# A change to a kernel

A Trainium2 kernel in Tile for eight cores. Each change is traced through the code before it is run; then its result is given, and at the end why.

## The inputs

From the reference program:

~~~python
kernel_name = 'mk_adaln_ffn_d1_seqx_r8_eb8bde'
~~~

The reference program's inputs, by name, type and shape, before any split over the cores:

~~~text
x: bfloat16 [128, 32, 256]
cond_2048: bfloat16 [128, 256]
L0_cond_W_ih: bfloat16 [256, 768]
L0_cond_W_hh: bfloat16 [256, 768]
L0_cond_b_ih: bfloat16 [768]
L0_cond_b_hh: bfloat16 [768]
L0_ffn_w_gate_up: bfloat16 [2048, 256]
L0_ffn_w_proj: bfloat16 [256, 1024]
~~~

## The kernel

This version passes the check below.

~~~python
import concourse.bass as bass
import concourse.tile as tile
from concourse import mybir
F32 = mybir.dt.float32
BF = mybir.dt.bfloat16
ACTF = mybir.ActivationFunctionType
ALU = mybir.AluOpType
ET = mybir.EngineType
B, T, D, H = 16, 32, 256, 1024
CORES = ("core_a", "core_b", "hbm")
def input_shard_spec():
    return {
        "x": (CORES, None, None),
        "cond_2048": (CORES, None),
        "L0_ffn_w_gate_up": (CORES, None),
        "L0_ffn_w_proj": (None, CORES),
    }
def kernel(tc, ins, outs):
    nc = tc.nc
    x, cond = ins["x"], ins["cond_2048"]
    w_ih, w_hh = ins["L0_cond_W_ih"], ins["L0_cond_W_hh"]
    b_ih, b_hh = ins["L0_cond_b_ih"], ins["L0_cond_b_hh"]
    w_gu, w_pj = ins["L0_ffn_w_gate_up"], ins["L0_ffn_w_proj"]
    out = outs[0]
    group = [list(range(8))]
    with (
        tc.sbuf_pool(name="const", bufs=1) as cp,
        tc.sbuf_pool(name="work", bufs=3) as wp,
        tc.psum_pool(name="psum", bufs=2) as pp,
    ):
        ident = cp.tile([128, 128], BF, name="ident")
        xt = [cp.tile([128, 256], BF, name=f"xt{c}") for c in range(4)]
        xtail = {}
        wih = cp.tile([128, 2, 768], BF, name="wih")
        whh = cp.tile([128, 2, 768], BF, name="whh")
        ct = cp.tile([B, 256], BF, name="ct")
        bias = cp.tile([12, 128], BF, name="bias")
        wn = cp.tile([128, 12, 64], BF, name="wn")
        x2 = [cp.tile([128, 2, 128], BF, name=f"x2_{c}") for c in range(4)]
        x4 = [cp.tile([128, 2, 128], BF, name=f"x4_{c}") for c in range(4)]
        hT = cp.tile([128, 2, T * B], BF, name="hT")
        h0 = cp.tile([128, 2, B], BF, name="h0")
        H0 = cp.tile([128, 2, B], BF, name="H0")
        wsend = cp.tile([128, 768], BF, name="wsend")
        every = cp.tile([128, 8, 768], BF, name="every")
        tr = [cp.tile([128, 2, B, 2], F32, name=f"tr{i}") for i in range(2)]
        selz = cp.tile([12, 6], BF, name="selz")
        sel4 = cp.tile([12, 6], BF, name="sel4")
        selR = cp.tile([12, 2, B], BF, name="selR")
        selZ = cp.tile([12, 2, B], BF, name="selZ")
        selN = cp.tile([12, 2, B, 2], BF, name="selN")
        ones = cp.tile([128, 1], BF, name="ones")
        mhalf = cp.tile([128, 1], F32, name="mhalf")
        warm = cp.tile([128, 8], F32, name="warm")
        pieces = [(0, 8, 1), (8, 8, 1), (16, 8, 1), (24, 4, 2), (28, 2, 4), (30, 2, 4)]
        recv = [cp.tile([n * B, 8, 256], BF, name=f"recv{i}") for i, (_, n, _) in enumerate(pieces)]
        def xsrc(t0, n):
            return x[:, t0 : t0 + n, :].rearrange("b t d -> t b d")
        nc.sync.dma_start(out=xt[0][:], in_=xsrc(0, 8))
        nc.scalar.dma_start(out=ct[:], in_=cond[:, :])
        nc.sync.dma_start(out=wih[:], in_=w_ih[:, :].rearrange("(k p) n -> p k n", p=128))
        nc.scalar.dma_start(out=bias[0:6, :], in_=b_ih[:].rearrange("(m p) -> m p", p=128))
        nc.scalar.dma_start(out=bias[6:12, :], in_=b_hh[:].rearrange("(m p) -> m p", p=128))
        nc.sync.dma_start(out=whh[:], in_=w_hh[:, :].rearrange("(k p) n -> p k n", p=128))
        nc.scalar.dma_start(
            out=wn[:, 0:8, :].rearrange("p (a g) e -> p a (g e)", a=2),
            in_=w_gu[:, :].rearrange("(a p) d -> p a d", p=128),
        )
        nc.sync.dma_start(
            out=wn[:, 8:12, :].rearrange("p (a g) e -> p a (g e)", a=2),
            in_=w_pj[:, :].rearrange("(a p) h -> p a h", p=128),
        )
        for c in range(1, 4):
            nc.sync.dma_start(out=xt[c][:], in_=xsrc(8 * c, 8))
        for i, (t0, n, _) in enumerate(pieces):
            if n == 8:
                xtail[i] = xt[t0 // 8]
            else:
                xtail[i] = cp.tile([n * B, 256], BF, name=f"xtail{i}")
                nc.sync.dma_start(out=xtail[i][:], in_=xsrc(t0, n))
        nc.gpsimd.memset(ident[:], 0.0)
        nc.gpsimd.affine_select(
            out=ident[:], in_=ident[:], compare_op=ALU.not_equal, fill=1.0,
            base=0, pattern=[[-1, 128]], channel_multiplier=1,
        )
        nc.vector.memset(warm[:], 0.0)
        nc.scalar.activation(out=warm[:], in_=warm[:], func=ACTF.Silu)
        for i in range(2):
            nc.vector.memset(tr[i][:], 0.0)
        nc.vector.memset(ones[:], 1.0)
        nc.vector.memset(mhalf[:], -0.5)
        nc.gpsimd.memset(selz[:], 0.0)
        nc.gpsimd.affine_select(
            out=selz[:], in_=selz[:], compare_op=ALU.not_equal, fill=2.0,
            base=-6, pattern=[[-1, 6]], channel_multiplier=1,
        )
        nc.gpsimd.affine_select(
            out=sel4[:], in_=selz[:], compare_op=ALU.not_equal, fill=4.0,
            base=0, pattern=[[-1, 6]], channel_multiplier=1,
        )
        nc.gpsimd.tensor_copy(
            out=selN[:, :, :, 0], in_=selz[:, 4:6].unsqueeze(2).to_broadcast([12, 2, B])
        )
        nc.gpsimd.tensor_copy(
            out=selN[:, :, :, 1], in_=sel4[:, 4:6].unsqueeze(2).to_broadcast([12, 2, B])
        )
        nc.gpsimd.affine_select(
            out=selz[:], in_=selz[:], compare_op=ALU.not_equal, fill=2.0,
            base=0, pattern=[[-1, 6]], channel_multiplier=1,
        )
        nc.gpsimd.tensor_copy(
            out=selR[:], in_=selz[:, 0:2].unsqueeze(2).to_broadcast([12, 2, B])
        )
        nc.gpsimd.tensor_copy(
            out=selZ[:], in_=selz[:, 2:4].unsqueeze(2).to_broadcast([12, 2, B])
        )
        with (
            tc.collective(
                replica_groups=group,
                shared_outs=[every[:]] + [r[:] for r in recv],
                sems=1 + len(pieces),
            ) as cc,
            tc.manual_schedule(engines={ET.PE, ET.Activation, ET.DVE, ET.Pool}),
        ):
            mm = nc.tensor.matmul
            def x_transpose(c):
                p = pp.tile([128, 2, 128], BF, name="g")
                for k in range(2):
                    nc.tensor.transpose(p[:, k, :], xt[c][:, k * 128 : (k + 1) * 128], ident[:])
                return p
            def x_copy(c, p):
                nc.scalar.mul(out=x2[c][:], in_=p[:], mul=2.0)
                nc.vector.tensor_scalar_mul(x4[c][:], p[:], 4.0)
            Rt, Zt, Nt = {}, {}, {}
            def gi_items(c):
                items = []
                def openR():
                    Rt[c // 2] = pp.tile([128, 16, 2, B], F32, name="r")
                    mm(Rt[c // 2][:], lhsT=bias[:], rhs=selR[:].unsqueeze(1).to_broadcast([12, 16, 2, B]),
                       start=True, stop=False, skip_group_check=True)
                def openZ():
                    Zt[c // 2] = pp.tile([128, 16, 2, B], F32, name="z")
                    mm(Zt[c // 2][:], lhsT=bias[:], rhs=selZ[:].unsqueeze(1).to_broadcast([12, 16, 2, B]),
                       start=True, stop=False, skip_group_check=True)
                def openN():
                    Nt[c] = pp.tile([128, 8, 2, B, 2], F32, name="n")
                    mm(Nt[c][:].rearrange("p t m b s -> p t (m b s)"), lhsT=bias[:],
                       rhs=selN[:].rearrange("p m b s -> p (m b s)").unsqueeze(1).to_broadcast([12, 8, 64]),
                       start=True, stop=False, skip_group_check=True)
                ts = slice(8 * (c % 2), 8 * (c % 2) + 8)
                def one(g, m, k):
                    lhsT = wih[:, k, g * 256 + m * 128 : g * 256 + m * 128 + 128]
                    if g == 2:
                        mm(Nt[c][:, :, m, :, 1], lhsT=lhsT, rhs=x4[c][:, k, :].rearrange("p (t b) -> p t b", b=B),
                           start=False, stop=False, skip_group_check=True)
                    else:
                        dst = (Rt if g == 0 else Zt)[c // 2]
                        mm(dst[:, ts, m, :], lhsT=lhsT, rhs=x2[c][:, k, :].rearrange("p (t b) -> p t b", b=B),
                           start=False, stop=False, skip_group_check=True)
                if c % 2 == 0:
                    items.append((512, openR))
                for m in range(2):
                    for k in range(2):
                        items.append((128, lambda m=m, k=k: one(0, m, k)))
                items.append((512, openN))
                for m in range(2):
                    for k in range(2):
                        items.append((128, lambda m=m, k=k: one(2, m, k)))
                if c % 2 == 0:
                    items.append((512, openZ))
                for m in range(2):
                    for k in range(2):
                        items.append((128, lambda m=m, k=k: one(1, m, k)))
                return items
            def wblk(g, m, k):
                return whh[:, k, g * 256 + m * 128 : g * 256 + m * 128 + 128]
            def hr(t, v):
                for m in range(2):
                    for k in range(2):
                        mm(Rt[t // 16][:, t % 16, m, :], lhsT=wblk(0, m, k), rhs=v[:, k, :],
                           start=False, stop=False, skip_group_check=True)
            def hz(t, v):
                for m in range(2):
                    for k in range(2):
                        mm(Zt[t // 16][:, t % 16, m, :], lhsT=wblk(1, m, k), rhs=v[:, k, :],
                           start=False, stop=False, skip_group_check=True)
            def hn(t, v):
                for m in range(2):
                    for k in range(2):
                        mm(Nt[t // 8][:, t % 8, m, :, :], lhsT=wblk(2, m, k),
                           rhs=v[:, k, :].unsqueeze(2).to_broadcast([128, B, 2]),
                           start=False, stop=False, skip_group_check=True)
            pe_q, act_q, dve_q, pool_q = [], [], [], []
            hm, sq, po = {}, {}, {}
            def unit(i, j0):
                t0, n, nj = pieces[i]
                nt = n * B
                tok = slice(t0 * B, t0 * B + nt)
                if j0 == 0:
                    hm[i] = cp.tile([128, 8, nt], BF, name=f"hm{i}")
                    sq[i] = cp.tile([128, 8, nt], BF, name=f"sq{i}")
                g = pp.tile([128, 2, nj, nt], F32, name="g")
                first = True
                for s in range(2):
                    for a in range(nj):
                        j = j0 + a
                        for k in range(2):
                            o = k * 256 + (j % 2) * 128
                            mm(g[:, s, a, :], lhsT=every[:, 4 * s + j // 2, o : o + 128], rhs=hT[:, k, tok],
                               start=first, stop=False, skip_group_check=True)
                            first = False
                def b():
                    sl = wp.tile([128, nj, nt], BF, name="sl")
                    nc.scalar.activation(out=sl[:], in_=g[:, 0], func=ACTF.Silu)
                    def c():
                        hj = hm[i][:, j0 : j0 + nj, :]
                        nc.vector.tensor_mul(hj, sl[:], g[:, 1])
                        live[0] -= 1
                        def d():
                            nc.gpsimd.tensor_mul(sq[i][:, j0 : j0 + nj, :], hj, hj)
                            if j0 + nj == 8:
                                for j in range(0, 8, 2):
                                    pe_q.append((560, lambda j=j: proj(i, j), j == 0))
                        pool_q.append(d)
                    dve_q.append(c)
                act_q.append(b)
            def proj(i, j0):
                t0, n, _ = pieces[i]
                nt = n * B
                if j0 == 0:
                    po[i] = pp.tile([128, 257], F32, name="g")
                p = po[i]
                for j in (j0, j0 + 1):
                    mm(p[:nt, 0:256], lhsT=hm[i][:, j, :], rhs=every[:, j, 512:768],
                       start=j == 0, stop=False, skip_group_check=True)
                    mm(p[:nt, 256:257], lhsT=sq[i][:, j, :], rhs=ones[:], start=False, stop=False, skip_group_check=True)
                if j0 == 6:
                    def e():
                        ms = wp.tile([128, 1], F32, name="ms")
                        nc.vector.tensor_scalar(out=ms[:nt], in0=p[:nt, 256:257], scalar1=1.0 / H,
                                                scalar2=1.1920928955078125e-07, op0=ALU.mult, op1=ALU.add)
                        inv = wp.tile([128, 1], F32, name="inv")
                        def pw():
                            nc.gpsimd.tensor_tensor(out=inv[:nt], in0=ms[:nt], in1=mhalf[:nt], op=ALU.pow)
                            def f():
                                ot = wp.tile([128, 256], BF, name="ot")
                                nc.vector.scalar_tensor_tensor(out=ot[:nt], in0=p[:nt, 0:256], scalar=inv[:nt],
                                                               in1=xtail[i][:nt], op0=ALU.mult, op1=ALU.add)
                                live[0] -= 1
                                pool_q.append(lambda: send(i, ot))
                            dve_q.append(f)
                        pool_q.append(pw)
                    dve_q.append(e)
            def send(i, ot):
                t0, n, _ = pieces[i]
                nt = n * B
                inc = cc.remote_dma_broadcast_einops(recv[i][:], ot[:nt], remote_sem=cc.sems[1 + i], repeat="R p f -> S p R f")
                cc.wait_inc(cc.sems[1 + i], 16, acquire=[recv[i][:]])
                for r in range(8):
                    nc.sync.dma_start(
                        out=out[r * B : (r + 1) * B, t0 : t0 + n, :].rearrange("b t d -> t b d"),
                        in_=recv[i][:, r, :],
                    )
            live = [0]
            def run_pe(budget):
                while pe_q and budget > 0:
                    cost, f, need = pe_q[0]
                    if need and live[0] >= 2:
                        break
                    pe_q.pop(0)
                    live[0] += need
                    f()
                    budget -= max(cost, 1)
            def flush(q, n=99):
                for _ in range(min(n, len(q))):
                    q.pop(0)()
            def quant():
                asum = cp.tile([128, 12], F32, name="asum")
                sc = cp.tile([128, 12], BF, name="scl")
                hf = cp.tile([128, 12], F32, name="hf")
                m1 = cp.tile([128, 12, 64], BF, name="m1")
                m2 = cp.tile([128, 12, 64], BF, name="m2")
                wq = cp.tile([128, 12, 64], BF, name="wq")
                nc.vector.tensor_reduce(out=asum[:], in_=wn[:], axis=mybir.AxisListType.X, op=ALU.add,
                                        apply_absolute_value=True)
                nc.vector.tensor_scalar(out=sc[:], in0=asum[:], scalar1=1.0 / 64, scalar2=1e-8, op0=ALU.mult, op1=ALU.max)
                nc.vector.tensor_scalar_mul(hf[:], sc[:], 0.5)
                hb = hf[:].unsqueeze(2).to_broadcast([128, 12, 64])
                sb = sc[:].unsqueeze(2).to_broadcast([128, 12, 64])
                nc.vector.tensor_tensor(out=m1[:], in0=wn[:], in1=hb, op=ALU.is_gt)
                nc.vector.scalar_tensor_tensor(out=m2[:], in0=wn[:], scalar=-1.0, in1=hb, op0=ALU.mult, op1=ALU.is_gt)
                nc.gpsimd.tensor_tensor(out=m1[:], in0=m1[:], in1=m2[:], op=ALU.subtract)
                nc.gpsimd.tensor_tensor(out=wq[:], in0=m1[:], in1=sb, op=ALU.mult)
                return wq
            def quant_transpose(wq):
                p = pp.tile([128, 768], BF, name="g")
                w = wq[:].rearrange("p g e -> p (g e)")
                for k in range(2):
                    for a in range(2):
                        nc.tensor.transpose(p[:, k * 256 + a * 128 : k * 256 + a * 128 + 128],
                                            w[:, a * 256 + k * 128 : a * 256 + k * 128 + 128], ident[:])
                for a in range(2):
                    nc.tensor.transpose(p[:, 512 + a * 128 : 640 + a * 128], w[:, 512 + a * 128 : 640 + a * 128], ident[:])
                def cp1():
                    nc.scalar.copy(wsend[:, 0:384], p[:, 0:384])
                    nc.scalar.copy(wsend[:, 384:768], p[:, 384:768])
                act_q.append(cp1)
            def wgather():
                cc.remote_dma_broadcast_einops(every[:], wsend[:], remote_sem=cc.sems[0], repeat="R p f -> S p R f")
                cc.wait_inc(cc.sems[0], 16, acquire=[every[:]])
            p0 = x_transpose(0)
            x_copy(0, p0)
            pc = pp.tile([128, 2, B], BF, name="g")
            for k in range(2):
                nc.tensor.transpose(pc[:, k, :], ct[:, k * 128 : (k + 1) * 128], ident[:B, :B])
            nc.scalar.mul(out=H0[:], in_=pc[:], mul=2.0)
            nc.vector.tensor_copy(h0[:], pc[:])
            for _, f in gi_items(0):
                f()
            wq = quant()
            h_prev = h0[:]
            u = v = None
            for t in range(T):
                if t == 0:
                    hr(0, H0)
                    hn(0, H0)
                    hz(0, H0)
                else:
                    hr(t, u)
                    hn(t, u)
                    hz(t, Hs)
                nc.scalar.activation(out=tr[t % 2][:, :, :, 1], in_=Rt[t // 16][:, t % 16], func=ACTF.Tanh, scale=0.25)
                flush(dve_q, 1)
                flush(pool_q)
                s = wp.tile([128, 64], F32, name="s")
                nc.vector.tensor_tensor_scan(
                    out=s[:], data0=tr[t % 2][:].rearrange("p m b s -> p (m b s)"),
                    data1=Nt[t // 8][:, t % 8].rearrange("p m b s -> p (m b s)"),
                    initial=0.0, op0=ALU.mult, op1=ALU.add)
                tz = wp.tile([128, 2, B], F32, name="tz")
                nc.scalar.activation(out=tz[:], in_=Zt[t // 16][:, t % 16], func=ACTF.Tanh, scale=0.25)
                v = wp.tile([128, 2, B], BF, name="v")
                nc.vector.scalar_tensor_tensor(out=v[:], in0=tz[:], scalar=1.0, in1=h_prev, op0=ALU.add, op1=ALU.mult)
                n_ = wp.tile([128, 2, B], F32, name="n_")
                nc.scalar.activation(
                    out=n_[:], in_=s[:].rearrange("p (m b s) -> p m b s", m=2, s=2)[:, :, :, 1], func=ACTF.Tanh, scale=0.25)
                u = wp.tile([128, 2, B], BF, name="u")
                nc.vector.scalar_tensor_tensor(out=u[:], in0=tz[:], scalar=1.0, in1=n_[:], op0=ALU.subtract, op1=ALU.mult,
                                               reverse0=True)
                if t == 0:
                    for c in range(1, 4):
                        x_copy(c, x_transpose(c))
                if t == 2:
                    quant_transpose(wq)
                if t == 3:
                    pool_q.append(wgather)
                if t % 8 == 0 and t + 8 < T:
                    pe_q[0:0] = [(c_, f_, False) for c_, f_ in gi_items(t // 8 + 1)]
                for i, (t0, n, nj) in enumerate(pieces):
                    if t == max(t0 + n, 9):
                        for j0 in range(0, 8, nj):
                            pe_q.append((4 * nj * max(32, n * B), lambda i=i, j0=j0: unit(i, j0), True))
                run_pe(800)
                flush(act_q)
                if t + 1 < T:
                    hr(t + 1, v)
                    hn(t + 1, v)
                Hs = wp.tile([128, 2, B], BF, name="Hs")
                nc.vector.tensor_add(Hs[:], u[:], v[:])
                hdst = hT[:, :, t * B : (t + 1) * B]
                nc.gpsimd.tensor_scalar_mul(hdst, Hs[:], 0.5)
                h_prev = hdst
            i = len(pieces) - 1
            for j0 in range(0, 8, pieces[i][2]):
                pe_q.append((0, lambda i=i, j0=j0: unit(i, j0), True))
            while pe_q or act_q or dve_q or pool_q:
                flush(dve_q)
                flush(pool_q)
                run_pe(1)
                run_pe(1)
                flush(act_q)
~~~

## The check

Each version is built for the chip and then run in the instruction-level simulator with its race detector on. The run must end, and the outputs must be finite and agree with the reference within bounds. A version can fail by a data race, a semaphore race, a deadlock, NaN or inf, wrong values, a read of memory that it has not written, or a refusal by the build. The simulator fills memory that was never written with NaN and refuses most reads of bytes that still belong to an earlier tile. Tile gives a tile its slot at its first write; tiles of one tag take their slots in the order in which the code first writes them, while other ready work may be reordered; a deadlock over slots is found when the kernel is built. The race detector takes semaphore waits and drains, with what follows from them, as order. Queue order serves between TensorE's matmuls and transposes, except in the row-tile case below; on another engine it does not order a compute instruction's write after an earlier compute instruction's read, whatever the distance. It also counts as data races, when nothing orders them, two engines on one PSUM bank and 32-partition quadrant, reads included; two matmuls from different row tiles of one tiling mode into one bank and quadrant; and two Pool instructions in which different Q7 cores both read or both write the same 16 partitions, the cores being counted from each operand's start partition. A wait on an engine's compute instruction covers its earlier compute instructions. Most reads of SBUF or PSUM bytes last written under another tensor's name are refused, padding included.

## Change 1, to the kernel above

~~~diff
--- before.py
+++ after.py
@@ -52,17 +52,18 @@
         ones = cp.tile([128, 1], BF, name="ones")
         mhalf = cp.tile([128, 1], F32, name="mhalf")
         warm = cp.tile([128, 8], F32, name="warm")
-        pieces = [(0, 8, 1), (8, 8, 1), (16, 8, 1), (24, 4, 2), (28, 2, 4), (30, 2, 4)]
-        recv = [cp.tile([n * B, 8, 256], BF, name=f"recv{i}") for i, (_, n, _) in enumerate(pieces)]
+        pieces = [(4 * i, 4, 4) for i in range(7)] + [(28, 2, 8), (30, 1, 8), (31, 1, 4)]
+        groups = [(0, 8), (8, 8), (16, 8), (24, 6), (30, 2)]
+        recv = [cp.tile([128, n, 256], BF, name=f"recv{i}") for i, (_, n) in enumerate(groups)]
         def xsrc(t0, n):
             return x[:, t0 : t0 + n, :].rearrange("b t d -> t b d")
         nc.sync.dma_start(out=xt[0][:], in_=xsrc(0, 8))
-        nc.scalar.dma_start(out=ct[:], in_=cond[:, :])
-        nc.sync.dma_start(out=wih[:], in_=w_ih[:, :].rearrange("(k p) n -> p k n", p=128))
         nc.scalar.dma_start(out=bias[0:6, :], in_=b_ih[:].rearrange("(m p) -> m p", p=128))
         nc.scalar.dma_start(out=bias[6:12, :], in_=b_hh[:].rearrange("(m p) -> m p", p=128))
+        nc.sync.dma_start(out=wih[:], in_=w_ih[:, :].rearrange("(k p) n -> p k n", p=128))
+        nc.scalar.dma_start(out=ct[:], in_=cond[:, :])
         nc.sync.dma_start(out=whh[:], in_=w_hh[:, :].rearrange("(k p) n -> p k n", p=128))
-        nc.scalar.dma_start(
+        nc.sync.dma_start(
             out=wn[:, 0:8, :].rearrange("p (a g) e -> p a (g e)", a=2),
             in_=w_gu[:, :].rearrange("(a p) d -> p a d", p=128),
         )
@@ -72,7 +73,7 @@
         )
         for c in range(1, 4):
             nc.sync.dma_start(out=xt[c][:], in_=xsrc(8 * c, 8))
-        for i, (t0, n, _) in enumerate(pieces):
+        for i, (t0, n) in enumerate(groups):
             if n == 8:
                 xtail[i] = xt[t0 // 8]
             else:
@@ -118,7 +119,7 @@
             tc.collective(
                 replica_groups=group,
                 shared_outs=[every[:]] + [r[:] for r in recv],
-                sems=1 + len(pieces),
+                sems=1 + len(groups),
             ) as cc,
             tc.manual_schedule(engines={ET.PE, ET.Activation, ET.DVE, ET.Pool}),
         ):
@@ -129,7 +130,10 @@
                     nc.tensor.transpose(p[:, k, :], xt[c][:, k * 128 : (k + 1) * 128], ident[:])
                 return p
             def x_copy(c, p):
-                nc.scalar.mul(out=x2[c][:], in_=p[:], mul=2.0)
+                if c:
+                    nc.scalar.mul(out=x2[c][:], in_=p[:], mul=2.0)
+                else:
+                    nc.vector.tensor_scalar_mul(x2[c][:], p[:], 2.0)
                 nc.vector.tensor_scalar_mul(x4[c][:], p[:], 4.0)
             Rt, Zt, Nt = {}, {}, {}
             def gi_items(c):
@@ -190,51 +194,61 @@
                         mm(Nt[t // 8][:, t % 8, m, :, :], lhsT=wblk(2, m, k),
                            rhs=v[:, k, :].unsqueeze(2).to_broadcast([128, B, 2]),
                            start=False, stop=False, skip_group_check=True)
-            pe_q, act_q, dve_q, pool_q = [], [], [], []
-            hm, sq, po = {}, {}, {}
+            pe_q, gi_q, act_q, dve_q, pool_q = [], [], [], [], []
+            hm = [cp.tile([128, 8, n * B], BF, name=f"hm{i}") for i, (_, n) in enumerate(groups)]
+            sq = [cp.tile([128, 8, n * B], BF, name=f"sq{i}") for i, (_, n) in enumerate(groups)]
+            todo = [8 * n for _, n in groups]
+            live = [0]
             def unit(i, j0):
                 t0, n, nj = pieces[i]
                 nt = n * B
-                tok = slice(t0 * B, t0 * B + nt)
-                if j0 == 0:
-                    hm[i] = cp.tile([128, 8, nt], BF, name=f"hm{i}")
-                    sq[i] = cp.tile([128, 8, nt], BF, name=f"sq{i}")
+                last = t0 == T - 1
+                gr = [q for q, (g0, gn) in enumerate(groups) if g0 <= t0 < g0 + gn][0]
+                off = (t0 - groups[gr][0]) * B
                 g = pp.tile([128, 2, nj, nt], F32, name="g")
                 first = True
-                for s in range(2):
-                    for a in range(nj):
-                        j = j0 + a
+                for a in range(nj):
+                    j = j0 + a
+                    for s in range(2):
                         for k in range(2):
                             o = k * 256 + (j % 2) * 128
-                            mm(g[:, s, a, :], lhsT=every[:, 4 * s + j // 2, o : o + 128], rhs=hT[:, k, tok],
+                            rhs = Hlast[0][:, k, :] if last else hT[:, k, t0 * B : t0 * B + nt]
+                            mm(g[:, s, a, :], lhsT=every[:, 4 * s + j // 2, o : o + 128], rhs=rhs,
                                start=first, stop=False, skip_group_check=True)
                             first = False
                 def b():
                     sl = wp.tile([128, nj, nt], BF, name="sl")
-                    nc.scalar.activation(out=sl[:], in_=g[:, 0], func=ACTF.Silu)
+                    nc.scalar.activation(out=sl[:], in_=g[:, 0], func=ACTF.Silu, scale=0.5 if last else 1.0)
                     def c():
-                        hj = hm[i][:, j0 : j0 + nj, :]
-                        nc.vector.tensor_mul(hj, sl[:], g[:, 1])
+                        hj = hm[gr][:, j0 : j0 + nj, off : off + nt]
+                        if last:
+                            nc.vector.scalar_tensor_tensor(out=hj, in0=g[:, 1], scalar=0.5, in1=sl[:], op0=ALU.mult, op1=ALU.mult)
+                        else:
+                            nc.vector.tensor_mul(hj, sl[:], g[:, 1])
                         live[0] -= 1
                         def d():
-                            nc.gpsimd.tensor_mul(sq[i][:, j0 : j0 + nj, :], hj, hj)
-                            if j0 + nj == 8:
-                                for j in range(0, 8, 2):
-                                    pe_q.append((560, lambda j=j: proj(i, j), j == 0))
+                            nc.gpsimd.tensor_mul(sq[gr][:, j0 : j0 + nj, off : off + nt], hj, hj)
+                            todo[gr] -= nj * n
+                            if gr == len(groups) - 1:
+                                if last:
+                                    pe_q.extend([(280, lambda j=j: proj(gr, j, 1), j == 0) for j in range(j0, j0 + nj)])
+                            elif todo[gr] == 0:
+                                pe_q[0:0] = [(280, lambda j=j: proj(gr, j, 1), j == 0) for j in range(8)]
                         pool_q.append(d)
-                    dve_q.append(c)
+                    dve_q.append((70 + nj * nt, c))
                 act_q.append(b)
-            def proj(i, j0):
-                t0, n, _ = pieces[i]
+            po = {}
+            def proj(i, j0, nj):
+                t0, n = groups[i]
                 nt = n * B
                 if j0 == 0:
                     po[i] = pp.tile([128, 257], F32, name="g")
                 p = po[i]
-                for j in (j0, j0 + 1):
+                for j in range(j0, j0 + nj):
                     mm(p[:nt, 0:256], lhsT=hm[i][:, j, :], rhs=every[:, j, 512:768],
                        start=j == 0, stop=False, skip_group_check=True)
                     mm(p[:nt, 256:257], lhsT=sq[i][:, j, :], rhs=ones[:], start=False, stop=False, skip_group_check=True)
-                if j0 == 6:
+                if j0 + nj == 8:
                     def e():
                         ms = wp.tile([128, 1], F32, name="ms")
                         nc.vector.tensor_scalar(out=ms[:nt], in0=p[:nt, 256:257], scalar1=1.0 / H,
@@ -242,26 +256,26 @@
                         inv = wp.tile([128, 1], F32, name="inv")
                         def pw():
                             nc.gpsimd.tensor_tensor(out=inv[:nt], in0=ms[:nt], in1=mhalf[:nt], op=ALU.pow)
-                            def f():
-                                ot = wp.tile([128, 256], BF, name="ot")
-                                nc.vector.scalar_tensor_tensor(out=ot[:nt], in0=p[:nt, 0:256], scalar=inv[:nt],
-                                                               in1=xtail[i][:nt], op0=ALU.mult, op1=ALU.add)
-                                live[0] -= 1
-                                pool_q.append(lambda: send(i, ot))
-                            dve_q.append(f)
+                            ot = wp.tile([128, 256], BF, name="ot")
+                            def f(h):
+                                cs = slice(128 * h, 128 * h + 128)
+                                nc.vector.scalar_tensor_tensor(out=ot[:nt, cs], in0=p[:nt, cs], scalar=inv[:nt],
+                                                               in1=xtail[i][:nt, cs], op0=ALU.mult, op1=ALU.add)
+                                if h:
+                                    live[0] -= 1
+                                    pool_q.append(lambda: send(i, ot))
+                            dve_q.append((260, lambda: f(0)))
+                            dve_q.append((260, lambda: f(1)))
                         pool_q.append(pw)
-                    dve_q.append(e)
+                    dve_q.insert(0, (75, e))
             def send(i, ot):
-                t0, n, _ = pieces[i]
+                t0, n = groups[i]
                 nt = n * B
-                inc = cc.remote_dma_broadcast_einops(recv[i][:], ot[:nt], remote_sem=cc.sems[1 + i], repeat="R p f -> S p R f")
+                cc.remote_dma_broadcast_einops(recv[i][:], ot[:nt], remote_sem=cc.sems[1 + i], repeat="R (t b) f -> S (R b) t f", sizes={"t": n, "b": B})
                 cc.wait_inc(cc.sems[1 + i], 16, acquire=[recv[i][:]])
-                for r in range(8):
-                    nc.sync.dma_start(
-                        out=out[r * B : (r + 1) * B, t0 : t0 + n, :].rearrange("b t d -> t b d"),
-                        in_=recv[i][:, r, :],
-                    )
-            live = [0]
+                nc.sync.dma_start(
+                    out=out[:, t0 : t0 + n, :], in_=recv[i][:],
+                )
             def run_pe(budget):
                 while pe_q and budget > 0:
                     cost, f, need = pe_q[0]
@@ -270,29 +284,48 @@
                     pe_q.pop(0)
                     live[0] += need
                     f()
-                    budget -= max(cost, 1)
-            def flush(q, n=99):
-                for _ in range(min(n, len(q))):
+                    budget -= cost
+            def flush(q):
+                for _ in range(len(q)):
                     q.pop(0)()
-            def quant():
-                asum = cp.tile([128, 12], F32, name="asum")
-                sc = cp.tile([128, 12], BF, name="scl")
-                hf = cp.tile([128, 12], F32, name="hf")
-                m1 = cp.tile([128, 12, 64], BF, name="m1")
-                m2 = cp.tile([128, 12, 64], BF, name="m2")
-                wq = cp.tile([128, 12, 64], BF, name="wq")
-                nc.vector.tensor_reduce(out=asum[:], in_=wn[:], axis=mybir.AxisListType.X, op=ALU.add,
-                                        apply_absolute_value=True)
-                nc.vector.tensor_scalar(out=sc[:], in0=asum[:], scalar1=1.0 / 64, scalar2=1e-8, op0=ALU.mult, op1=ALU.max)
-                nc.vector.tensor_scalar_mul(hf[:], sc[:], 0.5)
-                hb = hf[:].unsqueeze(2).to_broadcast([128, 12, 64])
-                sb = sc[:].unsqueeze(2).to_broadcast([128, 12, 64])
-                nc.vector.tensor_tensor(out=m1[:], in0=wn[:], in1=hb, op=ALU.is_gt)
-                nc.vector.scalar_tensor_tensor(out=m2[:], in0=wn[:], scalar=-1.0, in1=hb, op0=ALU.mult, op1=ALU.is_gt)
-                nc.gpsimd.tensor_tensor(out=m1[:], in0=m1[:], in1=m2[:], op=ALU.subtract)
-                nc.gpsimd.tensor_tensor(out=wq[:], in0=m1[:], in1=sb, op=ALU.mult)
-                return wq
-            def quant_transpose(wq):
+            def flush_dve(budget):
+                while dve_q and budget > 0:
+                    cost, f = dve_q[0]
+                    if cost > budget:
+                        break
+                    dve_q.pop(0)
+                    f()
+                    budget -= cost
+            asum = cp.tile([128, 12], F32, name="asum")
+            sc = cp.tile([128, 12], BF, name="scl")
+            hf = cp.tile([128, 12], F32, name="hf")
+            m1 = cp.tile([128, 12, 64], BF, name="m1")
+            m2 = cp.tile([128, 12, 64], BF, name="m2")
+            wq = cp.tile([128, 12, 64], BF, name="wq")
+            qdone = []
+            def quant_items():
+                def red(q):
+                    nc.vector.tensor_reduce(out=asum[:, q], in_=wn[:, q], axis=mybir.AxisListType.X, op=ALU.add,
+                                            apply_absolute_value=True)
+                def scales():
+                    nc.vector.tensor_scalar(out=sc[:], in0=asum[:], scalar1=1.0 / 64, scalar2=1e-8, op0=ALU.mult, op1=ALU.max)
+                    nc.vector.tensor_scalar_mul(hf[:], sc[:], 0.5)
+                def cmp1(q):
+                    nc.vector.tensor_tensor(out=m1[:, q], in0=wn[:, q], in1=hf[:, q].unsqueeze(2).to_broadcast([128, 4, 64]), op=ALU.is_gt)
+                def cmp2(q):
+                    nc.vector.scalar_tensor_tensor(out=m2[:, q], in0=wn[:, q], scalar=-1.0,
+                                                   in1=hf[:, q].unsqueeze(2).to_broadcast([128, 4, 64]), op0=ALU.mult, op1=ALU.is_gt)
+                    def pl():
+                        nc.gpsimd.tensor_tensor(out=m1[:, q], in0=m1[:, q], in1=m2[:, q], op=ALU.subtract)
+                        nc.gpsimd.tensor_tensor(out=wq[:, q], in0=m1[:, q], in1=sc[:, q].unsqueeze(2).to_broadcast([128, 4, 64]), op=ALU.mult)
+                        qdone.append(q)
+                    pool_q.append(pl)
+                qs = [slice(4 * i, 4 * i + 4) for i in range(3)]
+                its = [(330, lambda q=q: red(q)) for q in qs] + [(160, scales)]
+                for q in qs:
+                    its += [(330, lambda q=q: cmp1(q)), (330, lambda q=q: cmp2(q))]
+                return its
+            def quant_transpose():
                 p = pp.tile([128, 768], BF, name="g")
                 w = wq[:].rearrange("p g e -> p (g e)")
                 for k in range(2):
@@ -313,11 +346,14 @@
             pc = pp.tile([128, 2, B], BF, name="g")
             for k in range(2):
                 nc.tensor.transpose(pc[:, k, :], ct[:, k * 128 : (k + 1) * 128], ident[:B, :B])
-            nc.scalar.mul(out=H0[:], in_=pc[:], mul=2.0)
+            nc.vector.tensor_scalar_mul(H0[:], pc[:], 2.0)
             nc.vector.tensor_copy(h0[:], pc[:])
-            for _, f in gi_items(0):
+            first = gi_items(0)
+            for cost, f in sorted(first, key=lambda cf: -cf[0]):
                 f()
-            wq = quant()
+            dve_q.extend(quant_items())
+            Hlast = [None]
+            wt, queued = None, set()
             h_prev = h0[:]
             u = v = None
             for t in range(T):
@@ -330,8 +366,9 @@
                     hn(t, u)
                     hz(t, Hs)
                 nc.scalar.activation(out=tr[t % 2][:, :, :, 1], in_=Rt[t // 16][:, t % 16], func=ACTF.Tanh, scale=0.25)
-                flush(dve_q, 1)
-                flush(pool_q)
+                if t:
+                    flush_dve(470)
+                    flush(pool_q)
                 s = wp.tile([128, 64], F32, name="s")
                 nc.vector.tensor_tensor_scan(
                     out=s[:], data0=tr[t % 2][:].rearrange("p m b s -> p (m b s)"),
@@ -347,35 +384,43 @@
                 u = wp.tile([128, 2, B], BF, name="u")
                 nc.vector.scalar_tensor_tensor(out=u[:], in0=tz[:], scalar=1.0, in1=n_[:], op0=ALU.subtract, op1=ALU.mult,
                                                reverse0=True)
-                if t == 0:
-                    for c in range(1, 4):
-                        x_copy(c, x_transpose(c))
-                if t == 2:
-                    quant_transpose(wq)
-                if t == 3:
+                if 1 <= t <= 3:
+                    x_copy(t, x_transpose(t))
+                if t % 8 == 2 and t + 8 < T:
+                    gi_q.extend(gi_items(t // 8 + 1))
+                if len(qdone) == 3 and wt is None:
+                    wt = t
+                    quant_transpose()
                     pool_q.append(wgather)
-                if t % 8 == 0 and t + 8 < T:
-                    pe_q[0:0] = [(c_, f_, False) for c_, f_ in gi_items(t // 8 + 1)]
                 for i, (t0, n, nj) in enumerate(pieces):
-                    if t == max(t0 + n, 9):
+                    if i not in queued and t >= t0 + n and wt is not None and t >= wt + 3:
+                        queued.add(i)
                         for j0 in range(0, 8, nj):
                             pe_q.append((4 * nj * max(32, n * B), lambda i=i, j0=j0: unit(i, j0), True))
-                run_pe(800)
+                quota = -(-len(gi_q) // max(1, 7 - t % 8))
+                spent = 0
+                for _ in range(quota):
+                    cost, f = gi_q.pop(0)
+                    f()
+                    spent += cost
+                run_pe(1200 - spent)
                 flush(act_q)
                 if t + 1 < T:
                     hr(t + 1, v)
                     hn(t + 1, v)
                 Hs = wp.tile([128, 2, B], BF, name="Hs")
                 nc.vector.tensor_add(Hs[:], u[:], v[:])
-                hdst = hT[:, :, t * B : (t + 1) * B]
-                nc.gpsimd.tensor_scalar_mul(hdst, Hs[:], 0.5)
-                h_prev = hdst
+                if t + 1 < T:
+                    hdst = hT[:, :, t * B : (t + 1) * B]
+                    nc.gpsimd.tensor_scalar_mul(hdst, Hs[:], 0.5)
+                    h_prev = hdst
+            Hlast[0] = Hs
             i = len(pieces) - 1
+            assert len(queued) == i
             for j0 in range(0, 8, pieces[i][2]):
                 pe_q.append((0, lambda i=i, j0=j0: unit(i, j0), True))
             while pe_q or act_q or dve_q or pool_q:
-                flush(dve_q)
+                run_pe(600)
+                flush(act_q)
+                flush_dve(99999)
                 flush(pool_q)
-                run_pe(1)
-                run_pe(1)
-                flush(act_q)
~~~

### Trace

1. The diff, in order.
- `pieces` becomes ten entries; `groups` has five. `recv` becomes `[128, n, 256]`.
- The loads move between queues; `xtail` and the semaphore count follow `groups`.
- `x_copy(0)` and `H0` move to DVE.
- `unit` takes several pieces per group and writes slices of `hm[gr]` and `sq[gr]`; the last piece reads `Hlast`.
- `proj` takes one `j`, `f` splits in halves, and `send` uses a new einops string and one output DMA.
- `run_pe`, `flush_dve` and `quant_items` change the queues; quant work is cut in three.
- The main loop gets `gi_q`, `wt`, `queued`, quotas, and no `hdst` at t=31. The tail loop is reordered.

2. Do pieces cover tokens and groups? Seven of four tokens reach 28, then 28–29, 30 and 31. `todo` starts at 64, 64, 64, 48, 16. Group 0: pieces 0 and 1, two units each, subtract 4*4 four times: 64. Group 3: 32 from t=24, then 8*2=16, total 48. Group 4 does not use zero; it keys on `last`. Offsets: t0=28 gives 64, width 32, ending at 96; t0=31 gives 16, ending at 32. Every column of `hm` and `sq` is written.

3. PSUM sizes. `g` is 2*4*64=512 fp32, 2*8*32=512, 2*8*16=256, 2*4*16=128; all within one 2 KiB bank. Tags r, z, n and g with two buffers fill eight banks, as before. Only the first matmul starts a group, so one clear per bank, then disjoint columns overwrite and k=1 accumulates. `proj` starts at `j == 0`; column 256 has a clear bit and overwrites. The Trainium skill's PSUM page states this clear-then-overwrite rule.

4. Does quant finish before any use? `dve_q` holds red at 330 three times, scales 160, then six of 330. With 470 per trip: t=1, 2, 3 one red each (160 does not fit the 140 left); t=4 scales, leaving 310; t=5 to 10 one compare each. `pl` is flushed right after `cmp2`, at t=6, 8, 10. So `qdone` is 3 at t=10, `wt`=10, `cp1` goes to ACT in that trip, and `wgather` is flushed at t=11, after it in the code. Units enter at t=13, after the `acquire` of `every`. No read precedes the gather.

5. Does `gi_q` finish in time? t=2: 13 items, quota ceil(13/5)=3; t=3: 3; t=4: 3; t=5: 2; t=6: 2. It is empty before `hn(8, v)` at the end of t=7. At t=10, 15 items go three a trip through t=14. t=18 repeats the first. `x2[1]` to `x2[3]` are made at t=1 to 3, before their use at 2, 10 and 18. `Nt[2]` takes the slot of `Nt[0]`, last read at t=7. At t=0 the sort by cost is stable and puts openR, openN, openZ first, so each bank is cleared before its 128-cost items.

6. Can slots of g deadlock? Each unit raises `live`, and `c` lowers it once the DVE read is in the stream; `proj` raises it at j=0 and `f(1)` lowers it. No more than two are open. Could a blocked `proj` at the front of `pe_q` starve? The tiles it waits for are closed by `c` or `f`, which sit in `dve_q`. The largest cost is 70+256=326, below 470, and `f` costs 260, so each trip advances. While p holds one slot, units turn over through the other; the allocator takes from a free pool. Transposes at t=1 to 3 and quant at t=10 run while `live` is 0. Two projects could overlap only with two slots, which the count allows.

7. Does the tail end? At t=31, piece 8 is queued since 31 >= 31; piece 9 never is, so `len(queued) == 9` holds. Last units cost 0 but stop at `live` 2; each tail pass drains ACT, DVE and Pool. The last piece's `d` adds `proj` for j 0–3, then 4–7. Piece 8's `c` and `d` precede these in the queues, so `hm` and `sq` are whole.

8. Last token values. `Hs` is 2h, since `hdst` is 0.5*Hs. The gate takes `scale=0.5`; the up branch takes `scalar=0.5`. The product equals silu(h·Wg)·(h·Wu). No later tile of tag Hs is made, so the slot stays. `hT` column 31 is unwritten, and piece 8 stops at column 30.

9. Operand legality. `c` for the last piece has one PSUM input, `g[:, 1]`, and `sl` in SBUF; `f` has `p` in PSUM, `xtail` in SBUF. Pool touches only SBUF, m1, m2, sc, sq and ms among it. DVE writing `x2[0]` and `H0` outputs bf16 to SBUF. Both `f` halves write disjoint columns of `ot`, first written after `pw` in order. Pool's `m1[:, q]` update and the next `cmp1` touch different slices, and Tile tracks them.

10. `send`. Source `ot[:nt]` is 128, 96 or 32 partitions, split `(t b)` with b=16; the target `(R b) t f` is 8*16=128 partitions by n by 256, exactly `recv[i]`. Does the source split step partitions in a later dim? The Trainium skill's DMA page says such an SBUF pattern mis-addresses. The helper's expansion, and whether its increments still total the 16 in `cc.wait_inc(cc.sems[1 + i], 16, ...)`, are not in the printed lines. The string names a well-formed mapping, each rank fills distinct partitions, and each semaphore serves one group. Nothing printed contradicts it.

11. Output. `out[:, t0:t0+n, :]` has batch r*16+b on partitions, matching `(R b)`, and token t in the second dim, matching `recv`. `xtail[3]` is 96 rows, `xtail[4]` 32, each loaded t-major like `ot`. Memory: `recv` falls from 24 KiB to 16 KiB per partition; `hm` and `sq` total the same.

12. Weighing. Queues drain, slots are bounded, and the values agree. The riskiest new access is the rearranged broadcast into `recv`; the shape match and `acquire=[recv[i][:]]` close what the lines show, leaving the helper's expansion as the residual doubt. The forecast is a pass.

Verdict before the run: it passes the check (chance of passing: 72 in 100).

### Result

The version passed the check.

## Why change 1 passed

A near version read memory that it had not written, or went out of bounds:

~~~text
concourse.bass_interp.WorkerFailure: Worker process crashed during simulation: 1 (exit code 1), 2 (exit code 1), 3 (exit code 1), 4 (exit code 1), 5 (exit code 1), 6 (exit code 1), 7 (exit code 1), 8 (exit code 1)
Worker 1 raised RuntimeError: Attempt to read data for sbuf tensor x2_1_114 (id: 17) accessed memory that's uninitialized
(The other workers' errors are in this exception's `raised`, and on stderr.)
~~~

From that version to this one:

~~~diff
--- before.py
+++ after.py
@@ -8,5 +8,4 @@
 ET = mybir.EngineType
 B, T, D, H = 16, 32, 256, 1024
-WT = 7
 CORES = ("core_a", "core_b", "hbm")
 def input_shard_spec():
@@ -304,4 +303,5 @@
             m2 = cp.tile([128, 12, 64], BF, name="m2")
             wq = cp.tile([128, 12, 64], BF, name="wq")
+            qdone = []
             def quant_items():
                 def red(q):
@@ -319,4 +319,5 @@
                         nc.gpsimd.tensor_tensor(out=m1[:, q], in0=m1[:, q], in1=m2[:, q], op=ALU.subtract)
                         nc.gpsimd.tensor_tensor(out=wq[:, q], in0=m1[:, q], in1=sc[:, q].unsqueeze(2).to_broadcast([128, 4, 64]), op=ALU.mult)
+                        qdone.append(q)
                     pool_q.append(pl)
                 qs = [slice(4 * i, 4 * i + 4) for i in range(3)]
@@ -353,4 +354,5 @@
             dve_q.extend(quant_items())
             Hlast = [None]
+            wt, queued = None, set()
             h_prev = h0[:]
             u = v = None
@@ -385,12 +387,13 @@
                 if 1 <= t <= 3:
                     x_copy(t, x_transpose(t))
-                if t % 8 == 0 and t + 8 < T:
+                if t % 8 == 2 and t + 8 < T:
                     gi_q.extend(gi_items(t // 8 + 1))
-                if t == WT:
+                if len(qdone) == 3 and wt is None:
+                    wt = t
                     quant_transpose()
-                if t == WT + 1:
                     pool_q.append(wgather)
                 for i, (t0, n, nj) in enumerate(pieces):
-                    if t == max(t0 + n, WT + 4):
+                    if i not in queued and t >= t0 + n and wt is not None and t >= wt + 3:
+                        queued.add(i)
                         for j0 in range(0, 8, nj):
                             pe_q.append((4 * nj * max(32, n * B), lambda i=i, j0=j0: unit(i, j0), True))
@@ -414,4 +417,5 @@
             Hlast[0] = Hs
             i = len(pieces) - 1
+            assert len(queued) == i
             for j0 in range(0, 8, pieces[i][2]):
                 pe_q.append((0, lambda i=i, j0=j0: unit(i, j0), True))
~~~

The change releases the input-gate matmuls by a quota per step and moves `x_copy(1)` to `x_copy(3)` from t=0 to t=1, 2, 3. The easiest break is a matmul issued before the code has written its operand. `if t % 8 == 2 and t + 8 < T:` closes it. At t=2 `gi_items(1)` enters `gi_q` and three of its 13 items run, one step after `x_copy(1)` wrote `x2[1]` and `x4[1]`. Chunks 2 and 3 start at t=10 and 18, long after t=2 and 3.

The near version had `if t % 8 == 0 and t + 8 < T:`. At t=0 the queue got 13 items and the quota was ceil(13/7)=2. Chunk 1 is odd, so no `openR` comes first, and the first item is `one(0, 0, 0)`, whose `rhs` is `x2[1]`. With `if 1 <= t <= 3:` skipping t=0, nothing had written that tile. The message names `x2_1` as uninitialized, which is this read. A second read ahead of its write lay behind it, which the message does not reach: with `WT = 7`, `quant_transpose` read all of `wq` at t=7, while Pool's last two slices of `wq` come at t=8 and 10. The test `if len(qdone) == 3 and wt is None:` closes that one.

The rule is the check's, shown by the message: a matmul's read of its operand needs an earlier write in the code. A writer placed later in the code cannot serve it. In the kernel before the change, `x_copy` for c=1 to 3 ran at t=0 ahead of the queueing.

Filling `gi_q` at `t % 8 == 2` still empties it at t=6, before `hn(8, v)` at the end of t=7.

On a chip. No chip run of this version is shown, and a pass in the simulator leaves that open.

The trace in hindsight. The forecast was right. Step 5 decided it: "before their use at 2, 10 and 18" is the condition whose breach the message reports, and step 4's count to t=10 covers the second read, though step 12 ranked the broadcast as riskier. Recounted: 13 items go 3, 3, 3, 2, 2 and 15 go three a trip.

Step 6, taken over all of `dve_q`, is false in "The largest cost is 70+256=326": `red`, `cmp1` and `cmp2` cost 330, still below 470, so progress holds.

The run settles step 10's doubt about the einops expansion in the simulator. The 16 also fits: a repeat= push adds 2 per sender, from eight senders, and `cc.wait_inc` holds later accesses to `acquire=[recv[i][:]]`. Step 11's 24 to 16 KiB recounts correctly.

To carry over. When a change spreads work over loop steps and delays the copies that feed it, compare the first step at which each queued item runs with the step that writes its operand, counting the items released on the very step of queueing.
